# A change to a kernel

A Trainium2 kernel in raw Bass. Each change is traced through the code before it is run; then its result is given, and at the end why.

## The inputs

From the reference program:

~~~python
kernel_name = 'mk_adaln_attn_ffn_d1_seqx_r4_480c71'
~~~

The reference program's inputs, by name, type and shape:

~~~text
x: float32 [32, 64, 256]
cond_256: float32 [32, 64]
L0_cond_rms_w: float32 [256]
L0_cond_wg_W: float32 [256, 8]
L0_cond_wg_b: float32 [8]
L0_cond_gg_W: float32 [64, 8]
L0_cond_gg_b: float32 [8]
L0_cond_W1: float32 [8, 256, 512]
L0_cond_b1: float32 [8, 512]
L0_cond_W2: float32 [8, 512, 512]
L0_cond_b2: float32 [8, 512]
L0_cond_W3: float32 [8, 512, 256]
L0_cond_b3: float32 [8, 256]
L0_attn_Wv: float32 [256, 256]
L0_attn_bv: float32 [256]
L0_attn_Wo: float32 [256, 256]
L0_attn_bo: float32 [256]
L0_cond2_Wq: float32 [256, 256]
L0_cond2_Wk: float32 [256, 256]
L0_cond2_Wv: float32 [256, 256]
L0_cond2_Wo: float32 [256, 256]
L0_cond2_g1w: float32 [256, 64]
L0_cond2_g1b: float32 [256]
L0_cond2_b1w: float32 [256, 64]
L0_cond2_b1b: float32 [256]
L0_cond2_g2w: float32 [256, 64]
L0_cond2_g2b: float32 [256]
L0_cond2_b2w: float32 [256, 64]
L0_cond2_b2b: float32 [256]
L0_cond2_gate_w: float32 [1024, 256]
L0_cond2_hid_w: float32 [1024, 256]
L0_cond2_out_w: float32 [256, 1024]
L0_ffn_slot_query: float32 [1, 16, 256]
L0_ffn_d_Wq: float32 [256, 256]
L0_ffn_d_Wk: float32 [256, 256]
L0_ffn_d_Wv: float32 [256, 256]
L0_ffn_d_Wo: float32 [256, 256]
L0_ffn_d_bq: float32 [256]
L0_ffn_d_bk: float32 [256]
L0_ffn_d_bv: float32 [256]
L0_ffn_d_bo: float32 [256]
L0_ffn_c_Wq: float32 [256, 256]
L0_ffn_c_Wk: float32 [256, 256]
L0_ffn_c_Wv: float32 [256, 256]
L0_ffn_c_Wo: float32 [256, 256]
L0_ffn_c_bq: float32 [256]
L0_ffn_c_bk: float32 [256]
L0_ffn_c_bv: float32 [256]
L0_ffn_c_bo: float32 [256]
L0_ffn_e_ln_g: float32 [16, 256]
L0_ffn_e_ln_b: float32 [16, 256]
L0_ffn_e_W1: float32 [16, 256, 1024]
L0_ffn_e_b1: float32 [16, 1024]
L0_ffn_e_Wg: float32 [16, 256, 1024]
L0_ffn_e_bg: float32 [16, 1024]
L0_ffn_e_W2: float32 [16, 1024, 256]
L0_ffn_e_b2: float32 [16, 256]
~~~

## The kernel

This version passes the check below. Parts that the changes do not touch are left out, as marked.

~~~python
from contextlib import ExitStack
import numpy as np
import concourse.bass as bass
from concourse import mybir
ALU = mybir.AluOpType
ACT = mybir.ActivationFunctionType
F32 = mybir.dt.float32
F32R = mybir.dt.float32r
BF16 = mybir.dt.bfloat16
U32 = mybir.dt.uint32
I32 = mybir.dt.int32
AX_X = mybir.AxisListType.X
P = 128
NB, S, D = 32, 64, 256
T = NB * S
TT = T // P
KD = D // P
DC = 64
E1, M1 = 8, 512
KM = M1 // P
SLOT = 256
NT = (2 * T + E1 * (SLOT - 1)) // SLOT
# ... lines 23 to 25 left out
NH, DH = 16, 16
HC = P // DH
FH = 1024
NS = 16
EPS = 1e-6
LN_EPS = 1e-5
SCALE = float(DH) ** -0.5
PB = 2 * P
NBODY = T // PB
W_V1, W_O1, W_Q2, W_K2, W_V2, W_DQ, W_DK, W_DV, W_DO, W_CQ, W_CK, W_CV, W_CO = range(13)
ROW_BV1, ROW_BO1, ROW_DBO, ROW_CBO = range(4)
COL_BV1, COL_DBQ, COL_DBK, COL_DBV, COL_CBQ, COL_CBK, COL_CBV = range(7)
class Env:
    pass
def scope(nc, ctx, tag):
    def sb(name, shape, dt=F32):
        return ctx.enter_context(nc.sbuf_tensor(f"{tag}_{name}", shape, dt))
    def ps(name, shape, dt=F32):
        return ctx.enter_context(nc.psum_tensor(f"{tag}_{name}", shape, dt))
    sems = []
    def sem(name):
        sems.append(nc.alloc_semaphore(name=f"{tag}_{name}"))
        return sems[-1]
    @ctx.callback
    def _():
        if sems:
            nc.clear_and_free_semaphores(sems)
            nc.all_engine_barrier()
    return sb, ps, sem
def bc(ap, axis, n):
    shape = list(ap.shape)
    return ap.unsqueeze(axis).to_broadcast(shape[:axis] + [n] + shape[axis:])
def mm3(nc, out, ah, al, bh, bl, start, stop):
    nc.tensor.matmul(out, ah, bh, start=start, stop=False)
    nc.tensor.matmul(out, al, bh, start=False, stop=False)
    return nc.tensor.matmul(out, ah, bl, start=False, stop=stop)
def f32(ap):
    return ap.bitcast(F32)
# ... lines 64 to 67 left out
        sb, ps, sem = scope(nc, ctx, "route")
# ... lines 69 to 74 left out
        xT = sb("xT", [P, KD, T])
        sq = [w.raw[1][0][:, t * D:(t + 1) * D] for t in range(4)] + [w.raw[1][1][:, t * D:(t + 1) * D] for t in range(8)] + [w.raw[1][2][:, t * D:(t + 1) * D] for t in range(4)]
        ss = sb("ss", [P, TT])
# ... lines 78 to 83 left out
        oh = sb("oh", [P, 2, TT, E1])
# ... lines 85 to 105 left out
        pC = ps("pC", [P, TT, E1])
        pL = ps("pL", [P, 512])
        pR = ps("pR", [P, TT, E1])
        pS = ps("pS", [P, TT, E1])
# ... lines 110 to 123 left out
        block = ctx.enter_context(nc.Block())
# ... lines 125 to 140 left out
        def _(pool):
            pool.dma_start(g.tri[:, :], dr.tri).then_inc(const_in, 16)
            pool.dma_start(g.rev[:, :], dr.rev).then_inc(const_in, 16)
            pool.dma_start(g.headmask[:, :], dr.headmask).then_inc(const_in, 16)
            pool.wait_ge(small_in, 16 * 7)
            pool.dma_start(w.hi[0][1][:, :], dr.w[1][0]).then_inc(w.w2h_in[0], 16)
# ... lines 147 to 308 left out
    sb, _, sem = scope(nc, ctx, "moew")
# ... lines 310 to 319 left out
def experts(nc, g, dr):
    with g.moe_scope, ExitStack() as ctx:
        sb, ps, sem = scope(nc, ctx, "moe")
        w = g.moe_weights
        raw_w, wh, wl = w.raw, w.hi, w.lo
        raw_in, w2h_in, wh_ok, wl_ok = w.raw_in, w.w2h_in, w.hi_ok, w.lo_ok
# ... lines 326 to 333 left out
        ys = [sb(f"ysb{a}", [P, 2, D]) for a in range(2)]
        pX = ps("pX", [P, KD, SLOT])
# ... lines 336 to 346 left out
        block = ctx.enter_context(nc.Block())
# ... lines 348 to 373 left out
            def store(j):
                pool.wait_ge(y_ok, j + 1)
                pool.dma_start(ys_v[j], ys[j % 2][:, :, :]).then_inc(y_out[j % 2], 16)
# ... lines 377 to 496 left out
        def _(dve):
            v = nc.vector
            def weight_low(j, l, part=None):
# ... lines 500 to 506 left out
                else:
                    dve.wait_ge(wh_ok[l], j + 1)
                v.tensor_tensor(wl[a][l][:, n], raw_w[a][l][:, n], f32(wh[a][l][:, n]), ALU.subtract).then_inc(wl_ok[l], 1)
            def x_low(j):
                dve.wait_ge(xh_ok, j + 1)
                v.tensor_tensor(xl[:, :, :], pX[:, :, :], f32(xh[:, :, :]), ALU.subtract).then_inc(xl_ok, 1)
            def hidden_low(j, l, i):
                dve.wait_ge(hh_ok[l], 2 * j + i + 1)
                s = slice(2 * i, 2 * i + 2)
                v.tensor_tensor(hl[l][:, s, :], ht[l][:, s, :], f32(hh[l][:, s, :]), ALU.subtract).then_inc(hl_ok[l], 1)
            def result(j):
# ... lines 518 to 522 left out
                v.tensor_tensor(ys[a][:, :, :], pY[:, :, :], bc(b3[a][:, :], 1, 2), ALU.add).then_inc(y_ok, 1)
# ... lines 524 to 527 left out
            x_low(0)
            for j in range(NT):
                if j > 0:
                    weight_low(j, 1, 1)
                if j > 0:
                    hidden_low(j - 1, 1, 1)
                hidden_low(j, 0, 0)
                hidden_low(j, 0, 1)
                if j + 1 < NT:
                    x_low(j + 1)
                if j > 0:
                    result(j - 1)
                if j + 1 < NT:
                    weight_low(j + 1, 0)
                    weight_low(j + 1, 1, 0)
                    weight_low(j + 1, 2)
# ... lines 544 to 551 stand in the diff
        n_dve = KX_DVE[0 if first else 1]
        NK = KD if first else 1
        wh = [sb(f"wh{n}", [P, KD, D], F32R) for n in range(nw)]
        wl = [sb(f"wl{n}", [P, KD, D], F32R) for n in range(nw)]
        if first:
            rch = [sb(f"rch{a}", [P, 8, 2]) for a in range(2)]
            otm = [sb(f"otm{a}", [P, 8, 2, DH]) for a in range(2)]
            gat = [[sb(f"gat{c}{a}", [P, D]) for a in range(2)] for c in range(2)]
            ya = [[sb(f"ya{c}{a}", [P, D]) for a in range(2)] for c in range(2)]
        else:
            woh = sb("woh", [P, 4, D], F32R)
            wol = sb("wol", [P, 4, D], F32R)
            oh = sb("oh", [P, 4, 2, S], F32R)
            ol = sb("ol", [P, 4, 2, S], F32R)
            junk = [sb(f"junk{a}", [P, D]) for a in range(2)]
            u1 = sb("u1", [P, KD, PB])
            u2 = sb("u2", [P, KD, PB])
        yt = [sb(f"yt{a}", [P, D]) for a in range(2)]
        ih = sb("ih", [P, KD, 4, 2, S], F32R)
        il = sb("il", [P, KD, 4, 2, S], F32R)
        qT = None if first else sb("qT", [P, KD, PB])
        kT = sb("kT", [P, KD, PB])
        kx = sb("kx", [P, KD, HC, PB])
        vst = [sb(f"vst{a}", [P, 8, 2, 2, DH]) for a in range(2)]
        mx = [sb(f"mx{c}", [P, HC]) for c in range(2)]
        sm = [sb(f"sm{c}", [P, HC]) for c in range(2)]
        rc = None if first else [sb(f"rc{c}", [P, HC]) for c in range(2)]
        df = [sb(f"df{c}", [P, HC, S]) for c in range(2)]
        ex = [sb(f"ex{c}", [P, HC, S]) for c in range(2)]
        pn = None if first else [sb(f"pn{c}", [P, HC, S]) for c in range(2)]
        pt = [sb(f"pt{c}", [P, 4, P]) for c in range(2)]
        b0 = ps("b0", [P, 512])
        b1 = ps("b1", [P, 512])
        b2 = ps("b2", [P, 512])
        pS = [ps(f"pS{c}", [P, HC, S]) for c in range(2)]
        pT = [ps(f"pT{c}", [P, 4, P]) for c in range(2)]
        pV = ps("pV", [P, 512])
        pVf = pV[:, :].rearrange("p (j b s) -> p j b s", j=4, b=2)
        pVt = pV[:, :].rearrange("p (j b n) -> p j b n", j=8, b=2)
        wh_ok, wl_ok, vz_ok = sem("wh_ok"), sem("wl_ok"), sem("vz_ok")
        gat_in = [[sem(f"gat_in{c}{a}") for a in range(2)] for c in range(2)]
        ya_ok, yt_ok, x_ps, u1_ok, u2_ok, ih_ok, il_ok = (sem(n) for n in ("ya_ok", "yt_ok", "x_ps", "u1_ok", "u2_ok", "ih_ok", "il_ok"))
        q_ps, k_ps, v_ps, q_sb, k_sb, kx_dve, kx_act, v_sb = (sem(n) for n in ("q_ps", "k_ps", "v_ps", "q_sb", "k_sb", "kx_dve", "kx_act", "v_sb"))
        s_ps, mx_ok, df_ok, ex_ok, sm_ok, rc_ok, pn_ok = (sem(n) for n in ("s_ps", "mx_ok", "df_ok", "ex_ok", "sm_ok", "rc_ok", "pn_ok"))
        pt_ps, pt_sb, pv_ps, oh_ok, ol_ok, o_ps, o_sb, ot_ok, sq_ok = (sem(n) for n in ("pt_ps", "pt_sb", "pv_ps", "oh_ok", "ol_ok", "o_ps", "o_sb", "ot_ok", "sq_ok"))
        ff_in = sem("ff_in")
        o_out = [sem(f"o_out{a}") for a in range(2)]
        block = ctx.enter_context(nc.Block())
# ... lines 600 to 612 left out
        if first:
            @block.sync
            def _(sp):
                def store(i, a):
                    sp.wait_ge(ot_ok, 2 * (2 * i + a) + 2)
                    for b in range(2):
                        sp.dma_start(dr.heads[bass.ds(4 * i + 2 * a + b, 1)].rearrange("o h q d -> (o q) h d"),
                                     otm[a][b * S:(b + 1) * S, :, :, :].rearrange("p j s d -> p (j s) d")).then_inc(o_out[a], 16)
# ... lines 621 to 641 left out
            def combine(i):
                for a in range(2):
                    t = 2 * i + a
                    pool.wait_ge(ya_ok, 2 * t + 2)
                    after(pool, x_ps, i)
                    nc.gpsimd.tensor_tensor(yt[a][:, :], ya[0][a][:, :], ya[1][a][:, :], ALU.add).then_inc(yt_ok, 1)
# ... lines 648 to 658 left out
            def body(i):
                if not closing(i):
                    biased(i + 1)
                softmax_end(2 * i)
                softmax_end(2 * i + 1)
# ... lines 664 to 834 left out
            def exps(t, c):
                act.wait_ge(df_ok, 2 * t + c + 1)
                after(act, pt_ps if first else pn_ok, 2 * t + c - 1)
                nc.scalar.activation(ex[c][:, :, :], df[c][:, :, :], ACT.Exp, scale=SCALE).then_inc(ex_ok, 1)
# ... lines 839 to 849 left out
            def weights(t):
                for c in range(2):
                    act.wait_ge(pt_ps, 2 * t + c + 1)
                    after(act, pv_ps, t)
                    nc.scalar.activation(pt[c][:, :, :], pT[c][:, :, :], ACT.Copy).then_inc(pt_sb, 1)
# ... lines 855 to 910 left out
        def _(dve):
# ... lines 912 to 923 left out
            def low(i):
                src = (b0[:, :] if first else u2[:, :, :].rearrange("p k n -> p (k n)")).rearrange("p (k b s) -> p k b s", k=KD, b=4)
                dve.wait_ge(ih_ok, KD * (i + 1))
                for k in range(KD):
                    last = v.tensor_tensor(il[:, k, :, :, :], bc(src[:, k, :, :], 2, 2), f32(ih[:, k, :, :, :]), ALU.subtract)
                    last.then_inc(il_ok, 1)
# ... lines 930 to 954 left out
            def sums(t, a):
                for c in range(2):
# ... lines 957 to 961 left out
                    if first:
                        after(dve, ot_ok, 2 * t - 2)
                        v.reciprocal(rch[a][:, 4 * c:4 * c + 4, :], sm[c][:, :].rearrange("p (j s) -> p j s", s=2)).then_inc(rc_ok, 1)
                    else:
                        after(dve, pn_ok, n - 1)
                        v.reciprocal(rc[c][:, :], sm[c][:, :]).then_inc(rc_ok, 1)
            def results(t, a):
                if first:
                    dve.wait_ge(pv_ps, t + 1)
                    dve.wait_ge(rc_ok, 2 * t + 2)
                    if not (isinstance(t, int) and t < 2):
                        dve.wait_ge(o_out[a], 16 * (t - a))
                    for b in range(2):
                        r = slice(b * S, (b + 1) * S)
                        v.tensor_tensor(otm[a][r, :, :, :], pVt[r, :, b, :].rearrange("p j (s d) -> p j s d", s=2),
                                        bc(rch[a][r, :, :], 3, DH), ALU.mult).then_inc(ot_ok, 1)
                    return
                dve.wait_ge(oh_ok, 2 * t + 2)
                for b in range(2):
                    v.scalar_tensor_tensor(ol[:, :, b, :], pVf[:, :, b, :], g.batchmask[:, b:b + 1], f32(oh[:, :, b, :]),
                                           ALU.mult, ALU.subtract).then_inc(ol_ok, 1)
            def output(t):
                if first:
                    return
                dve.wait_ge(o_ps, t + 1)
                r = res[:, bass.ds(t, 1), :].rearrange("p o n -> p (o n)")
                v.tensor_tensor(out[:, bass.ds(t, 1), :].rearrange("p o n -> p (o n)"), b2[:, 0:D], r, ALU.add).then_inc(o_sb, 1)
            def body(i):
# ... lines 990 to 992 left out
                values(i, 0)
                if not opening(i):
                    output(2 * i - 2)
                softmax(2 * i)
# ... lines 997 to 999 left out
                if not opening(i):
                    results(2 * i - 1, 1)
                values(i, 1)
                if not closing(i):
                    low(i + 1)
                softmax(2 * i + 1)
                if not opening(i):
                    output(2 * i - 1)
                sums(2 * i + 1, 1)
            weight_low(0)
            if not first:
                weight_low(1)
                adapt(0)
            low(0)
            if not first:
                weight_low(2)
                weight_low(3)
            dve.wait_ge(vz_ok, 2)
            bodies(dve, body)
            results(TT - 2, 0)
            output(TT - 2)
# ... lines 1021 to 1169 stand in the diff
    with ExitStack() as ctx:
        sb, ps, sem = scope(nc, ctx, "ffn")
        wh = [sb(f"wh{n}", [P, KD * FH], F32R) for n in range(3)]
        wl = [sb(f"wl{n}", [P, KD * FH], F32R) for n in range(3)]
        ms = sb("ms", [P, TT])
        rv = sb("rv", [P, TT])
        inv = sb("inv", [P, TT])
        yt = [sb(f"yt{a}", [P, D]) for a in range(2)]
        u1 = sb("u1", [P, KD, 4, S])
        u2 = sb("u2", [P, KD, 4, S])
        ih = [sb(f"ih{a}", [P, KD, PB], F32R) for a in range(2)]
        il = [sb(f"il{a}", [P, KD, PB], F32R) for a in range(2)]
        sg = [sb(f"sg{r}", [P, 2, PB]) for r in range(2)]
        hf = [sb(f"hf{r}", [P, 2, PB]) for r in range(2)]
        hh = [sb(f"hh{r}", [P, 2, PB], F32R) for r in range(2)]
        hl = [sb(f"hl{r}", [P, 2, PB], F32R) for r in range(2)]
        pX = ps("pX", [P, KD, PB])
        pG = [ps(f"pG{r}", [P, 2, PB]) for r in range(2)]
        pH = [ps(f"pH{r}", [P, 2, PB]) for r in range(2)]
        pO = ps("pO", [P, 2, D])
        wh_ok, wl_ok, ms_ok, rv_ok, inv_ok, yt_ok, x_ps, u1_ok, u2_ok, ih_ok, il_ok = (
            sem(n) for n in ("wh_ok", "wl_ok", "ms_ok", "rv_ok", "inv_ok", "yt_ok", "x_ps", "u1_ok", "u2_ok", "ih_ok", "il_ok"))
        g_ps, h_ps, sg_ok, hf_ok, hh_ok, hl_ok, op_ps, o_sb = (
            sem(n) for n in ("g_ps", "h_ps", "sg_ok", "hf_ok", "hh_ok", "hl_ok", "op_ps", "o_sb"))
        block = ctx.enter_context(nc.Block())
        def after(eng, semaphore, value):
            if not (isinstance(value, int) and value <= 0):
                eng.wait_ge(semaphore, value)
        def pairs(eng, body):
# ... lines 1199 to 1208 left out
        def _(pe):
            w_h = [wh[n][:, :].rearrange("p (k m) -> p k m", k=KF if n == 2 else KD) for n in range(3)]
            w_l = [wl[n][:, :].rearrange("p (k m) -> p k m", k=KF if n == 2 else KD) for n in range(3)]
            def turn(i):
                pe.wait_ge(yt_ok, 2 * i + 2)
# ... lines 1214 to 1217 left out
                last.then_inc(x_ps, 1)
            def pair(i, j, a):
# ... lines 1220 to 1223 left out
                for w, bank, left, done in ((0, pG, sg_ok, g_ps), (1, pH, hf_ok, h_ps)):
                    if isinstance(i, int) and i == 0 and j < 2:
                        pe.wait_ge(wh_ok, w + 1)
# ... lines 1227 to 1319 left out
            def low(i, a):
                dve.wait_ge(ih_ok, i + 1)
                v.tensor_tensor(il[a][:, :, :], u2[:, :, :, :].rearrange("p k b s -> p k (b s)"), f32(ih[a][:, :, :]), ALU.subtract).then_inc(il_ok, 1)
# ... lines 1323 to 1331 left out
            def result(i):
                dve.wait_ge(op_ps, MP * i + MP)
                x2 = g.x[:, bass.ds(2 * i, 2), :]
                v.tensor_tensor(x2, pO[:, :, :], x2, ALU.add).then_inc(o_sb, 1)
# ... lines 1336 to 1358 left out
HS = HC * NS
# ... lines 1360 to 1368 left out
        sb, ps, sem = scope(nc, ctx, "slots")
        raw = [g.w_small[:, w] for w in (W_DK, W_CQ, W_DV)]
        wh = [sb(f"wh{n}", [P, KD, D], F32R) for n in range(3)]
        wl = [sb(f"wl{n}", [P, KD, D], F32R) for n in range(3)]
# ... lines 1373 to 1378 left out
        kT = sb("kT", [P, KD, PB])
        qT = sb("qT", [P, KD, PB])
        vt = sb("vt", [P, 2, D])
        mx = sb("mx", [P, KD, 4])
        df = sb("df", [P, KD, 4, S])
        ex = sb("ex", [P, KD, 4, S])
        sm = sb("sm", [P, KD, 4])
        rc = sb("rc", [P, KD, 4])
        pn = sb("pn", [P, KD, 4, S])
        pt = sb("pt", [P, KD, 2, HS])
        own = [sb(f"own{b}", [P, 4, NS, HC]) for b in range(2)]
        pX = ps("pX", [P, KD, PB])
# ... lines 1391 to 1393 left out
        pS = ps("pS", [P, KD, 4, S])
        pT = ps("pT", [P, KD, 2, HS])
        pU = [ps(f"pU{b}", [P, 2, KD, HC, NS]) for b in range(2)]
        wh_ok, wl_ok, sl_in, sq_ps, sq_ok, sx_ok = (sem(n) for n in ("wh_ok", "wl_ok", "sl_in", "sq_ps", "sq_ok", "sx_ok"))
        x_in, x_ps, xh_ok, xl_ok, k_ps, k_sb, q_ps, q_sb, q_out, v_ps, v_sb = (
            sem(n) for n in ("x_in", "x_ps", "xh_ok", "xl_ok", "k_ps", "k_sb", "q_ps", "q_sb", "q_out", "v_ps", "v_sb"))
        s_ps, mx_ok, df_ok, ex_ok, sm_ok, rc_ok, pn_ok, pt_ps, pt_sb, u_ps, own_ok, ot_ok = (
            sem(n) for n in ("s_ps", "mx_ok", "df_ok", "ex_ok", "sm_ok", "rc_ok", "pn_ok", "pt_ps", "pt_sb", "u_ps", "own_ok", "ot_ok"))
        block = ctx.enter_context(nc.Block())
# ... lines 1403 to 1415 left out
            def load(i):
                after(sp, x_ps, i)
                sp.dma_start(xt[:, :, :], g.x[:, bass.ds(2 * i, 2), :]).then_inc(x_in, 16)
            def store(i):
                sp.wait_ge(q_sb, KD * (i + 1))
                sp.dma_start(dr.q[bass.ds(i, 1)].rearrange("o p k n -> p (o k) n"), qT[:, :, :]).then_inc(q_out, 16)
# ... lines 1422 to 1439 left out
            def turn(i):
                pe.wait_ge(x_in, 16 * (i + 1))
                for a in range(2):
                    for k in range(KD):
                        last = nc.tensor.transpose(pX[:, k, a * P:(a + 1) * P], xt[:, a, k * P:(k + 1) * P], g.ident[:, :])
                last.then_inc(x_ps, 1)
# ... lines 1446 to 1520 left out
            def values(i):
                act.wait_ge(v_ps, i + 1)
                after(act, u_ps, i)
                nc.scalar.activation(vt[:, :, :], pVt[:, :, :], ACT.Copy).then_inc(v_sb, 1)
            def weights(i):
                act.wait_ge(pt_ps, i + 1)
                after(act, u_ps, i)
                nc.scalar.activation(pt[:, :, :, :], pT[:, :, :, :], ACT.Copy).then_inc(pt_sb, 1)
# ... lines 1529 to 1558 left out
            def low(i):
                dve.wait_ge(xh_ok, i + 1)
                v.tensor_tensor(xl[:, :, :], pX[:, :, :], f32(xh[:, :, :]), ALU.subtract).then_inc(xl_ok, 1)
# ... lines 1562 to 1595 left out
NG = NB // HC
def slot_norm(nc, g, dr):
    with ExitStack() as ctx:
        sb, ps, sem = scope(nc, ctx, "norm")
# ... lines 1600 to 1606 left out
        ss = sb("ss", [P, NG])
        ms = sb("ms", [P, NG])
        rv = sb("rv", [P, NG])
        inv = sb("inv", [P, NG])
        pO = [ps(f"pO{n}", [P, 2, D]) for n in range(NG // 2)]
        pR = [ps(f"pR{c}", [P, NG, P]) for c in range(KD)]
# ... lines 1613 to 1617 left out
        block = ctx.enter_context(nc.Block())
# ... lines 1619 to 1621 left out
        def _(sp):
            load_up(sp, g, dr, NS - 1, g.extra, g.extra_up)
            load_down(sp, g, dr, NS - 1, g.extra, g.extra_down)
# ... lines 1625 to 1687 left out
        sb, ps, sem = scope(nc, ctx, "sexp")
# ... lines 1689 to 1693 left out
        pA = [ps(f"pA{a}", [P, 512]) for a in range(2)]
        pT = [ps(f"pT{a}", [P, 4, 4, NB]) for a in range(2)]
        pY = [ps(f"pY{a}", [P, 512]) for a in range(2)]
        pR = [ps(f"pR{a}", [P, 512]) for a in range(2)]
        hs_ok, a_ps, uc_ok, t_ps, ub_ok, us_ok, uf_ok, y_ps, yc_ok, r_ps, o_ok = (
            sem(n) for n in ("hs_ok", "a_ps", "uc_ok", "t_ps", "ub_ok", "us_ok", "uf_ok", "y_ps", "yc_ok", "r_ps", "o_ok"))
        block = ctx.enter_context(nc.Block())
# ... lines 1701 to 1713 left out
        def weights(n, j):
            if isinstance(n, int) and n == 0:
                return g.extra, g.extra_up, g.extra_down, 16
            r = (j - 1) % NRING
            return g.ring[r], g.up_in[r], g.down_in[r], (n - 1 - r) * (16 // NRING) + 16
# ... lines 1719 to 1805 left out
            def result(n, j):
                dve.wait_ge(r_ps, n + 1)
                v.tensor_tensor(g.o2T[:, :, bass.ds(expert(n), 1), :].rearrange("p k o b -> p k (o b)"),
                                pR[j % 2][:, 0:KD * NB].rearrange("p (k b) -> p k b", k=KD),
                                g.baseT[:, :, bass.ds(expert(n), 1), :].rearrange("p k o b -> p k (o b)"), ALU.add).then_inc(o_ok, 1)
# ... lines 1811 to 1828 left out
        sb, ps, sem = scope(nc, ctx, "tok")
# ... lines 1830 to 1832 left out
        kx = sb("kx", [P, KD, 4, HC, NS])
        vx = sb("vx", [P, KD, 4, HC, NS])
        vo = sb("vo", [P, 4, KD, D])
        mx = sb("mx", [P, 2, KD, HC])
        df = sb("df", [P, 2, KD, HC, NS])
        ex = sb("ex", [P, 2, KD, HC, NS])
        sm = sb("sm", [P, 2, KD, HC])
        rc = sb("rc", [P, 2, KD, HC])
        pn = sb("pn", [P, 2, KD, HC, NS])
        pt = sb("pt", [P, 2, KD, P])
        xb = sb("xb", [P, 2, D])
        ot = [sb(f"ot{a}", [P, 2, D]) for a in range(2)]
        pVo = [ps(f"pVo{b}", [P, KD, D]) for b in range(4)]
        pS = ps("pS", [P, 2, KD, HC, NS])
        pT = ps("pT", [P, 2, KD, P])
        pO = [ps(f"pO{a}", [P, 2, D]) for a in range(2)]
        kv_ps, kv_sb, kx_ok, vx_ok, vo_ps, vo_sb = (sem(n) for n in ("kv_ps", "kv_sb", "kx_ok", "vx_ok", "vo_ps", "vo_sb"))
        s_ps, mx_ok, df_ok, ex_ok, sm_ok, rc_ok, pn_ok, pt_ps, pt_sb, o_ps, xb_ok, ot_ok = (
            sem(n) for n in ("s_ps", "mx_ok", "df_ok", "ex_ok", "sm_ok", "rc_ok", "pn_ok", "pt_ps", "pt_sb", "o_ps", "xb_ok", "ot_ok"))
        q_in = [sem(f"q_in{a}") for a in range(2)]
        o_out = [sem(f"o_out{a}") for a in range(2)]
        block = ctx.enter_context(nc.Block())
# ... lines 1855 to 1871 left out
            def load(i, a):
                after(sp, s_ps, i - 1)
                sp.dma_start(qt[a][:, :, :], dr.q[bass.ds(i, 1)].rearrange("o p k n -> p (o k) n")).then_inc(q_in[a], 16)
# ... lines 1875 to 1879 left out
            def body(i, a):
                after(pool, ot_ok, i)
                nc.gpsimd.tensor_tensor(xb[:, :, :], g.x1[:, bass.ds(2 * i, 2), :], bc(g.rows[:, ROW_CBO, :], 1, 2), ALU.add).then_inc(xb_ok, 1)
# ... lines 1883 to 1945 left out
            def weights(i):
                act.wait_ge(pt_ps, i + 1)
                after(act, o_ps, i)
                nc.scalar.activation(pt[:, :, :, :], pT[:, :, :, :], ACT.Copy).then_inc(pt_sb, 1)
            def values(i):
                for b in range(2):
                    act.wait_ge(vo_ps, 4 * i + b + 1)
                    after(act, o_ps, i)
                    nc.scalar.activation(vo[:, b, :, :], pVo[b][:, :, :], ACT.Copy).then_inc(vo_sb, 1)
            def store(i, a):
                act.wait_ge(ot_ok, i + 1)
                act.dma_start(dr.out[:, bass.ds(2 * i, 2), :], ot[a][:, :, :]).then_inc(o_out[a], 16)
# ... lines 1958 to 1974 left out
            def masked(i, to, source, done, used, per_body):
                after(dve, used, per_body * i)
                for c in range(KD):
                    v.tensor_tensor(to[:, c, :, :, :], bc(source[:, c, bass.ds(4 * i, 4), :], 2, HC), mask, ALU.mult).then_inc(done, 1)
# ... lines 1979 to 2004 left out
            def result(i, a):
                dve.wait_ge(o_ps, i + 1)
                dve.wait_ge(xb_ok, i + 1)
                if not (isinstance(i, int) and i < 2):
                    dve.wait_ge(o_out[a], 8 * (i - a))
                v.tensor_tensor(ot[a][:, :, :], pO[a][:, :, :], xb[:, :, :], ALU.add).then_inc(ot_ok, 1)
# ... lines 2011 to 2016 left out
    ident = np.eye(P, dtype=np.float32)
# ... lines 2018 to 2022 left out
    headmask = (p[:, None] // DH == np.arange(HC)[None, :]).astype(np.float32)
# ... lines 2024 to 2053 left out
    cols = [a["L0_attn_bv"], a[f + "d_bq"], a[f + "d_bk"], a[f + "d_bv"], a[f + "c_bq"], a[f + "c_bk"], a[f + "c_bv"]]
# ... lines 2055 to 2066 left out
        sb, ps, sem = scope(nc, ctx, "k")
        g = Env()
        g.x = sb("x", [P, TT, D])
        g.x1 = sb("x1", [P, TT, D])
        g.ident = sb("ident", [P, P])
        g.tri = sb("tri", [P, 2 * P])
        g.rev = sb("rev", [P, P])
        g.headmask = sb("headmask", [P, HC])
        g.batchmask = sb("batchmask", [P, 2])
        g.slot = [sb(f"slot{c}", [P, TT], U32) for c in range(2)]
        g.weight = [sb(f"weight{c}", [P, TT]) for c in range(2)]
        g.tile_expert = sb("tile_expert", [P, NT], I32)
        g.w_small = sb("w_small", [P, 13, KD, D])
        g.w_o1 = g.w_small[:, W_O1]
        g.wo4 = sb("wo4", [P, 4, D])
        g.rows = sb("rows", [P, 4, D])
        g.cols = sb("cols", [P, 7, KD])
        g.ada = sb("ada", [P, 4, KD, NB])
        g.inv1 = sb("inv1", [P, TT])
        route(nc, g, dr)
        experts(nc, g, dr)
        g.w_ff = sb("w_ff", [P, 3, KD * FH])
# ... lines 2089 to 2119 left out
    arrays, dr = {}, Env()
# ... lines 2121 to 2123 left out
        dr.__dict__[n] = nc.dram_tensor("in_" + n, v.shape, mybir.dt.from_np(v.dtype), kind="ExternalInput").ap()
    dr.w = [dr.w0, dr.w1, dr.w2]
    dr.xs = nc.dram_tensor("rows_of_experts", (NT * SLOT, D), F32, kind="Internal").ap()
    dr.ys = nc.dram_tensor("results_of_experts", (NT * SLOT, D), F32, kind="Internal").ap()
    dr.heads = nc.dram_tensor("results_of_heads", (NB, NH, S, DH), F32, kind="Internal").ap()
    dr.q = nc.dram_tensor("queries_of_tokens", (NBODY, P, KD, PB), F32, kind="Internal").ap()
    dr.out = nc.dram_tensor("out", (P, TT, D), F32, kind="ExternalOutput").ap()
# ... lines 2131 to 2133 left out
~~~

## The check

Each version is built for the chip and then run in the instruction-level simulator with its race detector on. The run must end, and the outputs must be finite and agree with the reference within bounds. A version can fail by a data race, a semaphore race, a deadlock, NaN or inf, wrong values, a read of memory that it has not written, or a refusal by the build. The simulator fills memory that was never written with NaN and refuses most reads of bytes that still belong to an earlier tile. The race detector takes semaphore waits and drains, with what follows from them, as order. Queue order serves between TensorE's matmuls and transposes, except in the row-tile case below; on another engine it does not order a compute instruction's write after an earlier compute instruction's read, whatever the distance. It also counts as data races, when nothing orders them, two engines on one PSUM bank and 32-partition quadrant, reads included; two matmuls from different row tiles of one tiling mode into one bank and quadrant; and two Pool instructions in which different Q7 cores both read or both write the same 16 partitions, the cores being counted from each operand's start partition. A wait on an engine's compute instruction covers its earlier compute instructions. Most reads of SBUF or PSUM bytes last written under another tensor's name are refused, padding included.

## Change 1, to the kernel above

~~~diff
--- before.py
+++ after.py
@@ -544,8 +544,395 @@
                 hidden_low(j, 1, 0)
             hidden_low(NT - 1, 1, 1)
             result(NT - 1)
+HD1 = DH + 1
+HR = 4
+def s_slot(j):
+    r, c, u = j // 4, j // 2 % 2, j % 2
+    return 4 * c + 2 * r + u
+def scores_of(nc, pS, q, kx, tok0, tokk):
+    last = None
+    for c in range(KD):
+        for r in range(2):
+            rows = slice(64 * r, 64 * r + 64)
+            for b in range(2):
+                last = nc.tensor.matmul(pS[b * S:(b + 1) * S, 8 * r + HR * c:8 * r + HR * c + HR, :],
+                                        q[rows, c, tok0 + b * S:tok0 + (b + 1) * S],
+                                        kx[rows, c, :, tokk + b * S:tokk + (b + 1) * S], start=True, stop=True)
+    return last
+def values_of(nc, bank, xT, w):
+    last = None
+    for b in range(4):
+        for k in range(KD):
+            for u in range(2):
+                last = nc.tensor.matmul(bank[u * S:(u + 1) * S, b, :, :], xT[:, k, b * S:(b + 1) * S],
+                                        w[:, k, :].rearrange("p (j s d) -> p j s d", j=8, s=2)[:, :, u, :], start=k == 0, stop=k == KD - 1)
+    return last
+def results_of(nc, bank, pt, vst, b0):
+    last = None
+    for j in range(8):
+        p = s_slot(j)
+        for b in range(2):
+            last = nc.tensor.matmul(bank[b * S:(b + 1) * S, 2 * p:2 * p + 2, :].rearrange("p s d -> p (s d)"), pt[:, j, b * S:(b + 1) * S],
+                                    vst[:, b0 + b, p, :, :].rearrange("p s d -> p (s d)"), start=True, stop=True)
+    return last
+def attention_first(nc, g, dr):
+    with ExitStack() as ctx:
+        sb, ps, sem = scope(nc, ctx, "attn1")
+        LAG = 2
+        gat = [[sb(f"gat{c}{a}", [P, D]) for a in range(2)] for c in range(2)]
+        ya = [sb(f"ya{a}", [P, D]) for a in range(2)]
+        yt = [sb(f"yt{a}", [P, D]) for a in range(2)]
+        xT = sb("xT", [P, KD, PB])
+        kT = sb("kT", [P, KD, PB])
+        kx = sb("kx", [P, KD, HR, PB])
+        m4 = sb("m4", [P, HR])
+        vst = [sb(f"vst{a}", [P, 4, 8, 2, HD1]) for a in range(2)]
+        mx = [sb(f"mx{a}", [P, NH]) for a in range(2)]
+        df = [sb(f"df{a}", [P, NH, S]) for a in range(2)]
+        ex = [sb(f"ex{a}", [P, NH, S]) for a in range(2)]
+        pt = sb("pt", [P, 8, P])
+        rc = [sb(f"rc{a}", [P, NH]) for a in range(2)]
+        otm = [sb(f"otm{a}", [P, NH, DH]) for a in range(2)]
+        rows = [sb(f"rows{a}", [P, 2, D]) for a in range(2)]
+        rT = sb("rT", [P, KD, PB])
+        xb = [sb(f"xb{a}", [P, 2, D]) for a in range(2)]
+        junk = [sb(f"junk{a}", [P, D]) for a in range(2)]
+        ss = sb("ss", [P, TT])
+        ms = sb("ms", [P, TT])
+        rv = sb("rv", [P, TT])
+        condT = sb("condT", [DC, NB])
+        adaw = sb("adaw", [DC, 4, D])
+        adab = sb("adab", [P, 4, KD])
+        pS = [ps(f"pS{a}", [P, NH, S]) for a in range(2)]
+        pA, pB, pC, pD = (ps(n, [P, 512]) for n in ("pA", "pB", "pC", "pD"))
+        four = lambda bank: bank[:, :].rearrange("p (j n) -> p j n", j=4)
+        two = lambda bank: bank[:, :].rearrange("p (k n) -> p k n", k=2)
+        pV = pC[:, :].rearrange("p (b j d) -> p b j d", b=4, j=8)
+        pR = pA[:, 0:NH * HD1].rearrange("p (h d) -> p h d", h=NH)
+        gat_in = [[sem(f"gat_in{c}{a}") for a in range(2)] for c in range(2)]
+        ya_ok, yt_ok, x_ps, xT_sb, k_ps, k_sb, kx_dve, kx_pool, m4_ok = (
+            sem(n) for n in ("ya_ok", "yt_ok", "x_ps", "xT_sb", "k_ps", "k_sb", "kx_dve", "kx_pool", "m4_ok"))
+        v_ps, v_sb, vz_ok, s_ps, mx_ok, df_ok, ex_ok, pt_ps, pt_sb = (
+            sem(n) for n in ("v_ps", "v_sb", "vz_ok", "s_ps", "mx_ok", "df_ok", "ex_ok", "pt_ps", "pt_sb"))
+        r_ps, rc_ok, ot_ok, rt_ps, rT_sb, o_ps, o_sb, xb_ok, sq_ok = (
+            sem(n) for n in ("r_ps", "rc_ok", "ot_ok", "rt_ps", "rT_sb", "o_ps", "o_sb", "xb_ok", "sq_ok"))
+        ada_in, ada_ps, ada_sb, ms_ok, rv_ok, inv_ok, ff_in = (
+            sem(n) for n in ("ada_in", "ada_ps", "ada_sb", "ms_ok", "rv_ok", "inv_ok", "ff_in"))
+        o_out = [sem(f"o_out{a}") for a in range(2)]
+        rows_in = [sem(f"rows_in{a}") for a in range(2)]
+        block = ctx.enter_context(nc.Block())
+        heads = dr.heads.rearrange("(n b) h (i l) d -> n (b h i) (l d)", b=4, l=S // 4)
+        @block.sync
+        def _(sp):
+            def store(t):
+                sp.wait_ge(ot_ok, t + 1)
+                for b in range(2):
+                    sp.dma_start(dr.heads[2 * t + b:2 * t + b + 1].rearrange("o h q d -> (o q) h d"),
+                                 otm[t % 2][b * S:(b + 1) * S, :, :]).then_inc(o_out[t % 2], 16)
+            def load(i):
+                for a in range(2):
+                    sp.wait_ge(o_out[a], 32 * (i + 1))
+                if i >= 2:
+                    sp.wait_ge(rt_ps, i - 1)
+                sp.dma_start(rows[i % 2][:, :, :], heads[i:i + 1].rearrange("o (s p) c -> p (o s) c", p=P)).then_inc(rows_in[i % 2], 16)
+            sp.dma_start(condT[:, :], dr.condT).then_inc(ada_in, 16)
+            sp.dma_start(adaw[:, :, :], dr.adaw).then_inc(ada_in, 16)
+            sp.dma_start(adab[:, :, :], dr.adab).then_inc(ada_in, 16)
+            for t in range(TT):
+                store(t)
+                if t == 0:
+                    sp.dma_start(g.w_ff[:, :, :], dr.w_ff).then_inc(ff_in, 16)
+                if t % 2 == 0 and t >= 2:
+                    load(t // 2 - 1)
+            load(NBODY - 1)
+            sp.wait_ge(ff_in, 16)
+        @block.gpsimd
+        def _(pool):
+            def gather(i):
+                for a in range(2):
+                    t = 2 * i + a
+                    for c in range(2):
+                        if i > 0:
+                            pool.wait_ge(yt_ok, t - 1)
+                            pool.wait_ge(ya_ok, t - 1)
+                        nc.gpsimd.indirect_dma_start(
+                            out=gat[c][a][:, :], out_offset=None, in_=dr.ys,
+                            in_offset=bass.IndirectOffsetOnAxis(ap=g.slot[c][:, t:t + 1], axis=0)).then_inc(gat_in[c][a], 16)
+            def residual(i):
+                if i >= 2:
+                    pool.wait_ge(o_sb, i - 1)
+                nc.gpsimd.tensor_tensor(xb[i % 2][:, :, :], g.x[:, 2 * i:2 * i + 2, :], bc(g.rows[:, ROW_BO1, :], 1, 2), ALU.add).then_inc(xb_ok, 1)
+            def masked(i):
+                pool.wait_ge(m4_ok, 1)
+                pool.wait_ge(k_sb, 2 * (i + 1))
+                nc.gpsimd.tensor_scalar(kx[:, :, HR - 1, :], kT[:, :, :], m4[:, HR - 1:HR], None, ALU.mult).then_inc(kx_pool, 1)
+            gather(0)
+            for a in range(2):
+                nc.gpsimd.memset(vst[a][:, :, :, :, :], 0.0).then_inc(vz_ok, 1)
+            pool.wait_ge(vz_ok, 2)
+            for a in range(2):
+                for u in range(2):
+                    nc.gpsimd.memset(vst[a][u * S:(u + 1) * S, :, :, u, DH:HD1], 1.0).then_inc(vz_ok, 1)
+            pool.wait_ge(vz_ok, 6)
+            gather(1)
+            masked(0)
+            for i in range(NBODY):
+                if i + 1 < NBODY:
+                    masked(i + 1)
+                if i + 2 < NBODY:
+                    gather(i + 2)
+                if i > 0:
+                    residual(i - 1)
+            residual(NBODY - 1)
+        @block.tensor
+        def _(pe):
+            def turn(i):
+                pe.wait_ge(yt_ok, 2 * i + 2)
+                if i > 0:
+                    pe.wait_ge(v_sb, 2 * i)
+                for a in range(2):
+                    for k in range(KD):
+                        last = nc.tensor.transpose(two(pC)[:, k, a * P:(a + 1) * P], yt[a][:, k * P:(k + 1) * P], g.ident[:, :])
+                last.then_inc(x_ps, 1)
+            def keys(i):
+                pe.wait_ge(xT_sb, i + 1)
+                if i - 2 - LAG >= 0:
+                    pe.wait_ge(o_sb, i - LAG - 1)
+                for m in range(KD):
+                    for k in range(KD):
+                        last = nc.tensor.matmul(two(pD)[:, m, :], g.w_small[:, W_V1, k, m * P:(m + 1) * P], xT[:, k, :], start=k == 0, stop=k == KD - 1)
+                last.then_inc(k_ps, 1)
+            def values(i):
+                pe.wait_ge(xT_sb, i + 1)
+                values_of(nc, pV, xT, g.w_small[:, W_V1]).then_inc(v_ps, 1)
+            def scores(t):
+                i = t // 2
+                pe.wait_ge(k_sb, 2 * (i + 1))
+                pe.wait_ge(kx_dve, (HR - 1) * (i + 1))
+                pe.wait_ge(kx_pool, i + 1)
+                if t >= 2:
+                    pe.wait_ge(df_ok, t - 1)
+                scores_of(nc, pS[t % 2], kT, kx, t % 2 * P, t % 2 * P).then_inc(s_ps, 1)
+            def turn_weights(t):
+                pe.wait_ge(ex_ok, t + 1)
+                for n, bank in enumerate((pA, pB)):
+                    if n == 0 and t > 0:
+                        pe.wait_ge(ot_ok, t)
+                    if n == 1 and t % 2 == 1 and t // 2 >= LAG:
+                        pe.wait_ge(rT_sb, t // 2 - LAG + 1)
+                    for j in range(4):
+                        last = nc.tensor.transpose(four(bank)[:, j, :], ex[t % 2][:, 8 * n + 2 * j:8 * n + 2 * j + 2, :].rearrange("p h k -> p (h k)"), g.ident[:, :])
+                    last.then_inc(pt_ps, 1)
+            def results(t):
+                pe.wait_ge(pt_sb, 2 * t + 2)
+                pe.wait_ge(v_sb, 2 * (t // 2 + 1))
+                results_of(nc, pR, pt, vst[t // 2 % 2], t % 2 * 2).then_inc(r_ps, 1)
+            def turn_rows(i):
+                pe.wait_ge(rows_in[i % 2], 16 * (i // 2 + 1))
+                for s in range(2):
+                    for k in range(KD):
+                        last = nc.tensor.transpose(two(pB)[:, k, s * P:(s + 1) * P], rows[i % 2][:, s, k * P:(k + 1) * P], g.ident[:, :])
+                last.then_inc(rt_ps, 1)
+            def product(i):
+                pe.wait_ge(rT_sb, i + 1)
+                if i + LAG + 1 < NBODY:
+                    pe.wait_ge(k_sb, 2 * (i + LAG + 2))
+                if i > 0:
+                    pe.wait_ge(o_sb, i)
+                for s in range(2):
+                    for k in range(KD):
+                        last = nc.tensor.matmul(two(pD)[:, s, :], rT[:, k, s * P:(s + 1) * P], g.w_o1[:, k, :], start=k == 0, stop=k == KD - 1)
+                last.then_inc(o_ps, 1)
+            turn(0)
+            pe.wait_ge(ada_in, 48)
+            pa = pB[:, 0:4 * KD * NB].rearrange("p (n k b) -> p n k b", n=4, k=KD)
+            for n in range(4):
+                for k in range(KD):
+                    last = nc.tensor.matmul(pa[:, n, k, :], adaw[:, n, k * P:(k + 1) * P], condT[:, :], start=True, stop=True)
+            last.then_inc(ada_ps, 1)
+            keys(0)
+            values(0)
+            turn(1)
+            scores(0)
+            pe.wait_ge(ada_sb, 1)
+            for i in range(NBODY):
+                t = 2 * i
+                scores(t + 1)
+                if i + 1 < NBODY:
+                    keys(i + 1)
+                turn_weights(t)
+                if i + 1 < NBODY:
+                    values(i + 1)
+                results(t)
+                if i >= LAG:
+                    turn_rows(i - LAG)
+                if i + 1 < NBODY:
+                    scores(t + 2)
+                turn_weights(t + 1)
+                if i >= LAG:
+                    product(i - LAG)
+                results(t + 1)
+                if i + 2 < NBODY:
+                    turn(i + 2)
+            for i in range(NBODY - LAG, NBODY):
+                turn_rows(i)
+                product(i)
+        @block.scalar
+        def _(act):
+            def weighted(i):
+                for a in range(2):
+                    t = 2 * i + a
+                    if i > 0:
+                        act.wait_ge(yt_ok, t - 1)
+                    act.wait_ge(gat_in[0][a], 16 * (i + 1))
+                    nc.scalar.activation(ya[a][:, :], gat[0][a][:, :], ACT.Copy, scale=g.weight[0][:, t:t + 1]).then_inc(ya_ok, 1)
+            def tokens_turned(i):
+                act.wait_ge(x_ps, i + 1)
+                if i > 0:
+                    act.wait_ge(v_ps, i)
+                nc.scalar.activation(xT[:, :, :], two(pC), ACT.Copy).then_inc(xT_sb, 1)
+            def keys(i):
+                act.wait_ge(k_ps, i + 1)
+                if i > 0:
+                    act.wait_ge(s_ps, 2 * i)
+                    act.wait_ge(kx_dve, (HR - 1) * i)
+                    act.wait_ge(kx_pool, i)
+                for m in range(KD):
+                    nc.scalar.activation(kT[:, m, :], two(pD)[:, m, :], ACT.Identity, bias=g.cols[:, COL_BV1, m:m + 1]).then_inc(k_sb, 1)
+            def weights(t):
+                for n, bank in enumerate((pA, pB)):
+                    act.wait_ge(pt_ps, 2 * t + n + 1)
+                    if t > 0:
+                        act.wait_ge(r_ps, t)
+                    nc.scalar.activation(pt[:, 4 * n:4 * n + 4, :], four(bank), ACT.Copy).then_inc(pt_sb, 1)
+            def exps(t):
+                act.wait_ge(df_ok, t + 1)
+                if t >= 2:
+                    act.wait_ge(pt_ps, 2 * (t - 1))
+                nc.scalar.activation(ex[t % 2][:, :, :], df[t % 2][:, :, :], ACT.Exp, scale=SCALE).then_inc(ex_ok, 1)
+            def rows_turned(i):
+                act.wait_ge(rt_ps, i + 1)
+                if i > 0:
+                    act.wait_ge(o_ps, i)
+                nc.scalar.activation(rT[:, :, :], two(pB), ACT.Copy).then_inc(rT_sb, 1)
+            def squares(i):
+                act.wait_ge(o_sb, i + 1)
+                for s in range(2):
+                    t = 2 * i + s
+                    if i > 0:
+                        act.wait_ge(sq_ok, t - 1)
+                    nc.scalar.activation(junk[s][:, :], g.x1[:, t, :], ACT.Square, accum_out=ss[:, t:t + 1]).then_inc(sq_ok, 1)
+            weighted(0)
+            tokens_turned(0)
+            keys(0)
+            weighted(1)
+            tokens_turned(1)
+            exps(0)
+            for i in range(NBODY):
+                t = 2 * i
+                if i + 1 < NBODY:
+                    keys(i + 1)
+                weights(t)
+                exps(t + 1)
+                if i >= LAG:
+                    rows_turned(i - LAG)
+                weights(t + 1)
+                if i + 2 < NBODY:
+                    weighted(i + 2)
+                if i + 1 < NBODY:
+                    exps(t + 2)
+                if i + 2 < NBODY:
+                    tokens_turned(i + 2)
+                if i > LAG:
+                    squares(i - LAG - 1)
+            for i in range(NBODY - LAG, NBODY):
+                rows_turned(i)
+                squares(i - 1)
+            squares(NBODY - 1)
+            act.wait_ge(rv_ok, 1)
+            nc.scalar.activation(g.inv1[:, :], rv[:, :], ACT.Sqrt).then_inc(inv_ok, 1)
+        @block.vector
+        def _(dve):
+            v = nc.vector
+            def combine(i):
+                for a in range(2):
+                    t = 2 * i + a
+                    dve.wait_ge(gat_in[1][a], 16 * (i + 1))
+                    dve.wait_ge(ya_ok, t + 1)
+                    if i > 0:
+                        dve.wait_ge(x_ps, i)
+                    v.scalar_tensor_tensor(yt[a][:, :], gat[1][a][:, :], g.weight[1][:, t:t + 1], ya[a][:, :], ALU.mult, ALU.add).then_inc(yt_ok, 1)
+            def masked(i):
+                dve.wait_ge(k_sb, 2 * (i + 1))
+                if i > 0:
+                    dve.wait_ge(s_ps, 2 * i)
+                for s in range(HR - 1):
+                    v.tensor_scalar(kx[:, :, s, :], kT[:, :, :], m4[:, s:s + 1], None, ALU.mult).then_inc(kx_dve, 1)
+            def values(i):
+                dve.wait_ge(v_ps, i + 1)
+                if i == 0:
+                    dve.wait_ge(vz_ok, 6)
+                if i >= 2:
+                    dve.wait_ge(r_ps, 2 * (i - 1))
+                for u in range(2):
+                    r = slice(u * S, (u + 1) * S)
+                    v.tensor_tensor(vst[i % 2][r, :, :, u, 0:DH], pV[r, :, :, :],
+                                    bc(g.rows[r, ROW_BV1, :].rearrange("p (j s d) -> p j s d", j=8, s=2)[:, :, u, :], 1, 4), ALU.add).then_inc(v_sb, 1)
+            def softmax(t):
+                a = t % 2
+                dve.wait_ge(s_ps, t + 1)
+                v.tensor_reduce(mx[a][:, :], pS[a][:, :, :], AX_X, ALU.max).then_inc(mx_ok, 1)
+                dve.wait_ge(mx_ok, t + 1)
+                if t >= 2:
+                    dve.wait_ge(ex_ok, t - 1)
+                v.tensor_tensor(df[a][:, :, :], pS[a][:, :, :], bc(mx[a][:, :], 2, S), ALU.subtract).then_inc(df_ok, 1)
+            def results(t):
+                a = t % 2
+                dve.wait_ge(r_ps, t + 1)
+                v.reciprocal(rc[a][:, :], pR[:, :, DH]).then_inc(rc_ok, 1)
+                dve.wait_ge(rc_ok, t + 1)
+                if t >= 2:
+                    dve.wait_ge(o_out[a], 32 * (t // 2))
+                v.tensor_tensor(otm[a][:, :, :], pR[:, :, 0:DH], bc(rc[a][:, :], 2, DH), ALU.mult).then_inc(ot_ok, 1)
+            def output(i):
+                dve.wait_ge(o_ps, i + 1)
+                dve.wait_ge(xb_ok, i + 1)
+                v.tensor_tensor(g.x1[:, 2 * i:2 * i + 2, :], two(pD), xb[i % 2][:, :, :], ALU.add).then_inc(o_sb, 1)
+            v.tensor_tensor(m4[:, :], g.headmask[:, 0:HR], g.headmask[:, HR:2 * HR], ALU.add).then_inc(m4_ok, 1)
+            dve.wait_ge(m4_ok, 1)
+            combine(0)
+            dve.wait_ge(ada_ps, 1)
+            dve.wait_ge(ada_in, 48)
+            v.tensor_tensor(g.ada[:, :, :, :], pB[:, 0:4 * KD * NB].rearrange("p (n k b) -> p n k b", n=4, k=KD), bc(adab[:, :, :], 3, NB), ALU.add).then_inc(ada_sb, 1)
+            combine(1)
+            masked(0)
+            values(0)
+            softmax(0)
+            for i in range(NBODY):
+                t = 2 * i
+                softmax(t + 1)
+                if i + 1 < NBODY:
+                    masked(i + 1)
+                results(t)
+                if i + 1 < NBODY:
+                    values(i + 1)
+                    softmax(t + 2)
+                if i + 2 < NBODY:
+                    combine(i + 2)
+                if i >= LAG:
+                    output(i - LAG)
+                results(t + 1)
+            for i in range(NBODY - LAG, NBODY):
+                output(i)
+            dve.wait_ge(sq_ok, TT)
+            v.tensor_scalar(ms[:, :], ss[:, :], 1.0 / D, EPS, ALU.mult, ALU.add).then_inc(ms_ok, 1)
+            dve.wait_ge(ms_ok, 1)
+            v.reciprocal(rv[:, :], ms[:, :]).then_inc(rv_ok, 1)
 KX_DVE = (4, 4)
 def self_attention(nc, g, dr, first, w_raw, wo_raw, res, out, ssq):
+    if first:
+        attention_first(nc, g, dr)
+        return
     with ExitStack() as ctx:
         sb, ps, sem = scope(nc, ctx, "attn1" if first else "attn2")
         nw = len(w_raw)
@@ -1021,149 +1408,7 @@
             results(TT - 1, 1)
             output(TT - 1)
 def project_first(nc, g, dr):
-    with ExitStack() as ctx:
-        sb, ps, sem = scope(nc, ctx, "proj")
-        wh = sb("wh", [P, KD, D], F32R)
-        wl = sb("wl", [P, KD, D], F32R)
-        rows = [sb(f"rows{a}", [P, 2, D]) for a in range(2)]
-        oh = [sb(f"oh{a}", [P, KD, PB], F32R) for a in range(2)]
-        ol = [sb(f"ol{a}", [P, KD, PB], F32R) for a in range(2)]
-        xb = [sb(f"xb{a}", [P, 2, D]) for a in range(2)]
-        junk = [sb(f"junk{a}", [P, D]) for a in range(2)]
-        ss = sb("ss", [P, TT])
-        ms = sb("ms", [P, TT])
-        rv = sb("rv", [P, TT])
-        condT = sb("condT", [DC, NB])
-        adaw = sb("adaw", [DC, 4, D])
-        adab = sb("adab", [P, 4, KD])
-        pX = [ps(f"pX{a}", [P, KD, PB]) for a in range(2)]
-        pO = [ps(f"pO{a}", [P, 2, D]) for a in range(2)]
-        pA = ps("pA", [P, 4, KD, NB])
-        wh_ok, wl_ok, x_ps, oh_ok, ol_ok, xb_ok, o_ps, o_sb, sq_ok = (
-            sem(n) for n in ("wh_ok", "wl_ok", "x_ps", "oh_ok", "ol_ok", "xb_ok", "o_ps", "o_sb", "sq_ok"))
-        ada_in, ada_ps, ada_sb, ms_ok, rv_ok, inv_ok = (sem(n) for n in ("ada_in", "ada_ps", "ada_sb", "ms_ok", "rv_ok", "inv_ok"))
-        rows_in = [sem(f"rows_in{a}") for a in range(2)]
-        block = ctx.enter_context(nc.Block())
-        heads = dr.heads.rearrange("(n b) h (i l) d -> n (b h i) (l d)", b=4, l=S // 4)
-        def pairs(eng, body):
-            body(0, 0)
-            body(1, 1)
-            with eng.Fori(1, NBODY // 2) as p:
-                body(2 * p, 0)
-                body(2 * p + 1, 1)
-        def again(i):
-            return not (isinstance(i, int) and i < 2)
-        def tiles(t, i):
-            return t[:, bass.ds(2 * i, 2), :]
-        @block.sync
-        def _(sp):
-            sp.dma_start(condT[:, :], dr.condT).then_inc(ada_in, 16)
-            sp.dma_start(adaw[:, :, :], dr.adaw).then_inc(ada_in, 16)
-            sp.dma_start(adab[:, :, :], dr.adab).then_inc(ada_in, 16)
-            def body(i, a):
-                if again(i):
-                    sp.wait_ge(x_ps, i - 1)
-                sp.dma_start(rows[a][:, :, :], heads[bass.ds(i, 1)].rearrange("o (s p) c -> p (o s) c", p=P)).then_inc(rows_in[a], 16)
-            pairs(sp, body)
-        @block.gpsimd
-        def _(pool):
-            def body(i, a):
-                if again(i):
-                    pool.wait_ge(o_sb, i - 1)
-                nc.gpsimd.tensor_tensor(xb[a][:, :, :], tiles(g.x, i), bc(g.rows[:, ROW_BO1, :], 1, 2), ALU.add).then_inc(xb_ok, 1)
-            pairs(pool, body)
-        @block.tensor
-        def _(pe):
-            def turn(i, a):
-                pe.wait_ge(rows_in[a], 8 * (i - a) + 16)
-                if again(i):
-                    pe.wait_ge(oh_ok, i - 1)
-                    pe.wait_ge(ol_ok, i - 1)
-                for s in range(2):
-                    for k in range(KD):
-                        last = nc.tensor.transpose(pX[a][:, k, s * P:(s + 1) * P], rows[a][:, s, k * P:(k + 1) * P], g.ident[:, :])
-                last.then_inc(x_ps, 1)
-            def product(i, a):
-                pe.wait_ge(oh_ok, i + 1)
-                pe.wait_ge(ol_ok, i + 1)
-                if again(i):
-                    pe.wait_ge(o_sb, i - 1)
-                for s in range(2):
-                    for k in range(KD):
-                        last = mm3(nc, pO[a][:, s, :], oh[a][:, k, s * P:(s + 1) * P], ol[a][:, k, s * P:(s + 1) * P],
-                                   wh[:, k, :], wl[:, k, :], k == 0, k == KD - 1)
-                last.then_inc(o_ps, 1)
-            turn(0, 0)
-            pe.wait_ge(wh_ok, 1)
-            pe.wait_ge(wl_ok, 1)
-            turn(1, 1)
-            pe.wait_ge(ada_in, 48)
-            for n in range(4):
-                for k in range(KD):
-                    last = nc.tensor.matmul(pA[:, n, k, :], adaw[:, n, k * P:(k + 1) * P], condT[:, :], start=True, stop=True)
-            last.then_inc(ada_ps, 1)
-            product(0, 0)
-            with pe.Fori(1, NBODY // 2) as p:
-                turn(2 * p, 0)
-                product(2 * p - 1, 1)
-                turn(2 * p + 1, 1)
-                product(2 * p, 0)
-            product(NBODY - 1, 1)
-        @block.scalar
-        def _(act):
-            nc.scalar.activation(wh[:, :, :], g.w_o1, ACT.Copy).then_inc(wh_ok, 1)
-            def body(i, a):
-                act.wait_ge(x_ps, i + 1)
-                if again(i):
-                    act.wait_ge(o_ps, i - 1)
-                nc.scalar.activation(oh[a][:, :, :], pX[a][:, :, :], ACT.Copy).then_inc(oh_ok, 1)
-            def squares(i):
-                act.wait_ge(o_sb, i + 1)
-                for s in range(2):
-                    if not (isinstance(i, int) and i < 1):
-                        act.wait_ge(sq_ok, 2 * i + s - 1)
-                    nc.scalar.activation(junk[s][:, :], g.x1[:, bass.ds(2 * i + s, 1), :].rearrange("p o n -> p (o n)"), ACT.Square,
-                                         accum_out=ss[:, bass.ds(2 * i + s, 1)]).then_inc(sq_ok, 1)
-            for i in range(4):
-                body(i, i % 2)
-                if i >= 2:
-                    squares(i - 2)
-            with act.Fori(2, NBODY // 2) as p:
-                body(2 * p, 0)
-                squares(2 * p - 2)
-                body(2 * p + 1, 1)
-                squares(2 * p - 1)
-            squares(NBODY - 2)
-            squares(NBODY - 1)
-            act.wait_ge(rv_ok, 1)
-            nc.scalar.activation(g.inv1[:, :], rv[:, :], ACT.Sqrt).then_inc(inv_ok, 1)
-        @block.vector
-        def _(dve):
-            v = nc.vector
-            dve.wait_ge(wh_ok, 1)
-            v.tensor_tensor(wl[:, :, :], g.w_o1, f32(wh[:, :, :]), ALU.subtract).then_inc(wl_ok, 1)
-            def low(i, a):
-                dve.wait_ge(oh_ok, i + 1)
-                v.tensor_tensor(ol[a][:, :, :], pX[a][:, :, :], f32(oh[a][:, :, :]), ALU.subtract).then_inc(ol_ok, 1)
-            def result(i, a):
-                dve.wait_ge(o_ps, i + 1)
-                dve.wait_ge(xb_ok, i + 1)
-                v.tensor_tensor(tiles(g.x1, i), pO[a][:, :, :], xb[a][:, :, :], ALU.add).then_inc(o_sb, 1)
-            low(0, 0)
-            low(1, 1)
-            dve.wait_ge(ada_ps, 1)
-            v.tensor_tensor(g.ada[:, :, :, :], pA[:, :, :, :], bc(adab[:, :, :], 3, NB), ALU.add).then_inc(ada_sb, 1)
-            result(0, 0)
-            with dve.Fori(1, NBODY // 2) as p:
-                low(2 * p, 0)
-                result(2 * p - 1, 1)
-                low(2 * p + 1, 1)
-                result(2 * p, 0)
-            result(NBODY - 1, 1)
-            dve.wait_ge(sq_ok, TT)
-            v.tensor_scalar(ms[:, :], ss[:, :], 1.0 / D, EPS, ALU.mult, ALU.add).then_inc(ms_ok, 1)
-            dve.wait_ge(ms_ok, 1)
-            v.reciprocal(rv[:, :], ms[:, :]).then_inc(rv_ok, 1)
+    pass
 KF = FH // P
 MP = KF // 2
 def swiglu(nc, g, dr):
~~~

### Trace

**Step 1. The diff, in order.**
- New helpers `s_slot`, `scores_of`, `values_of`, `results_of`, with `HD1 = 17` and `HR = 4`.
- New `attention_first`: SBUF `gat`, `ya`, `yt`, `xT`, `kT`, `kx`, `m4`, `vst`, `mx`, `df`, `ex`, `pt`, `rc`, `otm`, `rows`, `rT`, `xb`, `junk`, statistics and adaLN tiles; PSUM `pS` ×2, `pA..pD`; about 42 semaphores.
- Its streams are SP (stores, `w_ff`, row loads), Pool (gathers, `vst` fill, mask 3, residual), PE, ACT and DVE, unrolled over NBODY = 8, TT = 16, with LAG = 2.
- `self_attention` returns early when `first`.
- `project_first` becomes `pass`; its work (rows, `g.x1`, `g.ada`, `g.inv1`) moves into the new function.

**Step 2. Space.** `pS[a]` is 16·64·4 = 4096 B, two banks each; with `pA..pD` the total is 8 banks. The old first attention also took 8 (3+2+2+1). In SBUF the new scope is near 69 KB: kx 8192, vst 8704, df 8192, ex 8192, four 4096-byte groups (gat, pt, rows, xb), adaw 4096, the rest 2 KB pieces. Printed persistent tiles are about 95 KB. The ffn scope with the same persistents needs more than 69 KB. It fits.

**Step 3. Do the head permutations agree?** `m4 = headmask[0:4] + headmask[4:8]` selects, in each 64-row half, local head s. Scores for real head 8c+4r+s land at position 8r+4c+s. `s_slot(j)` swaps bits 2 and 1 of the pair index and is its own inverse: position pair 2 maps to real pair 4, heads 8 and 9 (c=1, r=0), and position 8·0+4·1 = 4 is pair 2. `results_of` takes `pt[:, j]` by position and `vst[..., p]` by real pair, writing real columns. Consistent.

**Step 4. Row tiles in one bank?** r=0 writes heads 0..7 (512 fp32, bank 0 of `pS`) and r=1 writes heads 8..15 (bank 1), so the row tiles keep separate banks. The b halves are different column tiles in different quadrants.

**Step 5. Flags.** `values_of` order is b, k, u. For one b, k=0 starts on quadrants 0-1 then 2-3, and k=1 adds; the next b's start clears bits only after the previous b is complete. The Trainium skill's PSUM page says a start clears bits and leaves data, so finished columns survive. Scores and results are single matmuls. Keys and products finish each half of `pD` before starting the other.

**Step 6. vst content.** Zero fill, `wait_ge(vz_ok, 2)`, then ones at `[u half, ..., u, DH]`. The u=1 fill starts at partition 64, so different Q7 cores write there than in the full memset, but the wait separates them. `pool.wait_ge(vz_ok, 6)` separates them from later full-width Pool work. DVE `values(0)` waits for 6 and writes only `0:DH`. Column 16 then gives the denominator. Every byte read by `results_of` is written.

**Step 7. Shared bank pC.** `turn(i)` waits `v_sb >= 2i`, so DVE has evacuated values(i-1). `values(i)` waits `xT_sb >= i+1`, so ACT has read the turned tokens. At i=1: v_sb 2, then xT_sb 2. `xT` is rewritten only after `v_ps >= i`; the keys matmuls precede values on PE.

**Step 8. Shared bank pD.** In body i, `keys(i+1)` follows `product(i-3)`, whose output gives o_sb = i-2. With j=i+1 the wait is `j-LAG-1` = i-2. For i=3: wait 1, product 0. Earlier keys are covered by `scores(2i+1)` waiting `k_sb >= 2(i+1)`. `product(i-2)` waits k_sb 2(i+2), covering keys(i+1), and waits `o_sb >= i-2`. In the tail, products 6 and 7 omit the k_sb wait, but scores(14) already waited for 16. Closed for first, middle and last.

**Step 9. Banks pA and pB.** `turn_weights(t)` on pA waits `ot_ok >= t`, so both DVE reads of `pR` for t-1 are finished; results(t-1) had waited pt_sb 2t. `pR(t)` is written after pt_sb 2t+2. `turn_rows(i-2)` takes pB after pt_sb of t; the odd turn waits rT_sb i-1, exactly that row turn's count. The adaLN product in pB is released by `pe.wait_ge(ada_sb, 1)` before the loop.

**Step 10. Can DVE overwrite what it still reads?** For `mx[a]`, no direct wait is printed, but s_ps t+1 follows PE's `df_ok >= t-1`. For `rc[a]`, r_ps t+1 follows PE's ot_ok wait for t. `df` waits ex_ok t-1, `kx` waits s_ps 2i, `yt` waits x_ps i, `vst` waits r_ps 2(i-1), and `otm` waits o_out. Their write-after-write cases follow the same chains.

**Step 11. ACT and Pool reuse.** `kT` waits s_ps 2i, kx_dve 3i and kx_pool i. Pool's `masked(i)` has no s_ps wait, but ACT observed s_ps 2i before raising k_sb. `pt` waits r_ps t, `ex` pt_ps 2(t-1), `rT` o_ps i, `junk` sq_ok t-1, `ya` yt_ok t-1, `xb` o_sb i-1. Each is the count of its last reader.

**Step 12. DMA semaphores.** `otm` reuse waits 32·(t//2), the full total of earlier stores in that slot. `load(i)` follows `store(2i+2)`, so can o_out[0] pass 32(i+1) through the newer store? DVE had already seen 32(i+1) before raising the ot_ok that released that store, so the older stores are complete. o_out[1] has nothing newer in flight. `load(7)` waits 256 on both. `rows_in` reuse waits rt_ps i-1. Gathers wait on both readers of the previous slot, who waited for the full counts; ada_in waits 48.

**Step 13. Deadlock walk.** Startup: gather 0 → weighted/combine 0 → turn 0 → ada product → keys 0; gather 1 needs yt_ok 2, which combine(0) gives, before Pool blocks in `masked(0)`. PE's turn(1) needs v_sb 2; DVE reaches values(0) after combine(1), which needs only x_ps 1. Body 3: scores 7, keys 4, weights 6, values 4, results 6, rows 1 (loaded at t=4), scores 8, weights 7 (ot_ok 7 from DVE results(6)), product 1 (xb_ok 2 from Pool body 2), results 7, turn 5. DVE combine(5) needs weighted(5), after ACT weights(7), whose PE input needs only earlier DVE work. Tail: rows and products 6, 7; outputs 6, 7; squares 5, 6, 7; sq_ok reaches 16. No cycle.

**Step 14. Operand rules and removed waits.** The DVE two-SBUF-input operations start in equal quadrants; values at r=64 uses bias rows at 64. Pool touches only SBUF. Three free dimensions already appear in passing code. The removed project waits go with its own buffers; the new streams cover heads-to-rows by o_out and `g.x1` by o_sb. Plain fp32 operands replace the hi/lo splits, so precision is not given up. Lines 600-641 of the old path are partly unseen.

**Step 15. Weighing.** No fault was found. The riskiest new access is the shared `pD` between keys and lagged product, closed by `pe.wait_ge(o_sb, i - LAG - 1)` and `pe.wait_ge(k_sb, 2 * (i + LAG + 2))`. The residual risk lies in unseen builder rules or a skipped duty of the old first path. A pass is expected.

Verdict before the run: it passes the check (chance of passing: 87 in 100).

### Result

The version passed the check. It also gave the right result on a Trainium2 chip.

## Why change 1 passed

A near version deadlocked:

~~~text
DeadlockException: Deadlock detected!
simulate(): machine quiescent with 22 timeline(s) still parked — deadlock:
  Core 0: ACT waits for PE, PE waits for DVE, DVE waits for ACT.
  The program has branches, so an instruction said to be still to come may never run.
  Core 0: ACT is stuck at I-7197 (EventSemaphore, just before kernel.py:801): attn1_k_ps (Sem108) is 3 and must be >= 4. PE I-6422 (Matmult, kernel.py:703) would add 1, but comes 3 instructions after I-6419, where PE is stuck; 4 more instructions would add to it.
[cut]
~~~

From that version to this one:

~~~diff
--- before.py
+++ after.py
@@ -697,6 +697,6 @@
             def keys(i):
                 pe.wait_ge(xT_sb, i + 1)
-                if i - 1 - LAG >= 0:
-                    pe.wait_ge(o_sb, i - LAG)
+                if i - 2 - LAG >= 0:
+                    pe.wait_ge(o_sb, i - LAG - 1)
                 for m in range(KD):
                     for k in range(KD):
~~~

`pD` serves both `keys` and the lagged `product`, so the wait in `keys` must name a product already issued. PE issues `keys(i + 1)` early in loop body i and `product(i - LAG)` late in it. Hence before `keys(j)`, the newest product is j - 4, and its output brings `o_sb` to j - 3. The passing line waits for exactly that, `pe.wait_ge(o_sb, i - LAG - 1)`. The first case is `keys(4)`, which waits for 1 in body 3; `product(0)` stands in body 2. The rule is read from the code: a wait may not need an instruction queued behind it on the same engine.

The near version waited for `i - LAG` from i = 3. Then `keys(3)`, in body 2, wants `o_sb` at 1, but `product(0)` comes later in that same body. The message fits: `attn1_k_ps` is 3 and must be 4, and PE is stuck 3 instructions before the matmul that adds 1. ACT is therefore in `keys(3)`. DVE is likely in `masked(3)`, waiting for `k_sb` at 8, ahead of its `output(0)`; the message does not print DVE's instruction.

The looser count still protects the bank: `output(j - 4)` has read `pD` before `keys(j)` writes it. In the other direction, products 0 to 4 wait for `k_sb`; products 5 to 7 need no such wait, because `scores(14)` on PE has already waited for 16.

The trace in hindsight. The forecast was right. Step 8 decided it: its i = 3 case pairs wait 1 with product 0 and matches the passing line, and the last step named the same place as riskiest.

Step 13 is false in two phrases. Of combine(1) it says "which needs only x_ps 1"; it also waits for `gat_in[1][a]` at 32 and `ya_ok` at 3 and 4. It writes "product 1 (xb_ok 2"; `product` has no `xb_ok` wait, and `output(1)` on DVE has it. Neither changes the absence of a cycle.

Step 8 gives only products 6 and 7 as lacking the `k_sb` wait. `product(5)`, in loop body 7, lacks it too, since `i + LAG + 1 < NBODY` is false from i = 5; the same `scores(14)` wait covers it. Step 11 calls each count that of a last reader, but `junk` is never read: its `sq_ok` wait orders a write after the earlier write. Neither slip opens a race.

The run and the chip result settle the doubt about unseen builder rules and about any duty of the old first path; step 14 left part of that path unread.

To carry over. When a software-pipelined kernel shares a PSUM bank between an early stage and a lagged one, check that each reuse wait counts only work issued before it on the same engine, at the first iteration where the wait becomes active, and that the count still covers the last reader.
